# A change to a kernel

A Trainium2 kernel in raw Bass. Each change is traced through the code before it is run; then its result is given, and at the end why.

## The inputs

The reference program's inputs, by name, type and shape:

~~~text
L0_attn_hidden: float32 [16, 256, 128]
L0_attn_W_ctrl: float32 [128, 864]
L0_attn_b_ctrl: float32 [864]
L0_attn_W_block: float32 [64, 2, 2]
L0_attn_qconv_w: float32 [128, 4]
L0_attn_kconv_w: float32 [128, 4]
L0_attn_vconv_w: float32 [128, 4]
L0_attn_rms_m_w: float32 [8]
L0_attn_rms_v_w: float32 [128]
L0_attn_W_out: float32 [256, 128]
L0_attn_b_out: float32 [128]
L0_ffn_w_gate: float32 [352, 128]
L0_ffn_w_up: float32 [352, 128]
L0_ffn_w_down: float32 [128, 352]
~~~

## The kernel

This version passes the check below. Parts that the changes do not touch are left out, as marked.

~~~python
import concourse.bass as bass
from concourse import mybir
from contextlib import ExitStack
NB, NT, D = 16, 256, 128
NH, HD = 16, 8
# ... lines 6 to 11 stand in the diff
NG = NTOK // 128
QB = 16
HH = 8
LO = D // HH
NZ = 6
# ... lines 17 to 19 left out
def build(nc, hidden, wcols, bcols, conv_rows, conv_cols, wblk, wffn_gate, wffn_up, wffn_down,
# ... lines 21 to 23 left out
    MUL, ADD, SUB = ALU.mult, ALU.add, ALU.subtract
    with ExitStack() as ctx:
# ... lines 26 to 33 left out
        ident = sb("ident", [128, 128])
# ... lines 35 to 38 left out
        W_UG, W_ANG, W_CAND, W_Q, W_AB, W_OG = 0, 128, 256, 384, 768, 800
# ... lines 40 to 55 left out
        HID = [sb(f"HID{p}", [128, NG * F]) for p in range(2)]
        HM = sb("HM", [128, NG * F])
        wq_src = HID[1][:, 0:NWQ]
        PQ = sb("PQ", [128, 2, NM, 128])
# ... lines 60 to 68 left out
        XN = [sb(f"XN{p}", [128, NG, 128]) for p in range(2)]
# ... lines 70 to 72 left out
        XH, XM = sb("XH", [128, 512]), sb("XM", [128, 512])
# ... lines 74 to 76 left out
        h_s = sb("h_s", [128, 4, NG * F // QB])
        HQT = [sb(f"HQT{i}", [128, 3, 128]) for i in range(2)]
# ... lines 79 to 83 left out
        XNT = [sb(f"XNT{p}", [128, NB, CT]) for p in range(2)]
# ... lines 85 to 88 left out
        OC = sb("OC", [128, 2, NTOK])
        VSQ = V2
        LB = [sb(f"LB{p}", [128, LO, NZ, CT]) for p in range(2)]
        ABL = [sb(f"ABL{p}", [128, 4, CT]) for p in range(2)]
        SQ = sb("SQ", [128, LO, 2 * CT])
        ss, sr = sb("ss", [128, 2, 2 * CT]), sb("sr", [128, 2, 2 * CT])
        QK = [sb(f"QK{p}", [128, LO, 2, CT]) for p in range(2)]
        PR = sb("PR", [128, 2, LO, NM])
        CQ = sb("CQ", [128, 2, 2, NM])
        BC = [sb(f"BC{p}", [128, 2, 2, NM]) for p in range(2)]
        GA = [sb(f"GA{p}", [128, 2, NM]) for p in range(2)]
        A1B0 = sb("A1B0", [128, 2, NM])
        T1, T2 = sb("T1", [128, LO, NM]), sb("T2", [128, LO, NM])
        KH = [sb(f"KH{p}", [128, NM, 2, LO]) for p in range(2)]
        S = sb("S", [128, 2 * NM + 1, 2, HD, HD])
        MP = sb("MP", [128, 2, LO, HD])
        PD = sb("PD", [128, 2, 2, HD])
        DT = [sb(f"DT{p}", [128, NM, 2, LO]) for p in range(2)]
        OP = sb("OP", [128, 2, 128])
        OS = sb("OS", [128, 128])
        VP = sb("VP", [128, LO, 3])
        R = sb("R", [128, 2, NM, LO])
        TD = sb("TD", [128, NM, LO])
        RS = SQ[:, :, :].rearrange("q l t -> q (l t)")[:, 0:2 * NM * LO]
        rm, rq = sb("rm", [128, 64]), sb("rq", [128, 64])
        RO = [sb(f"RO{p}", [128, LO, CT]) for p in range(2)]
        VH = [sb(f"VH{p}", [128, HH, 3, CT]) for p in range(2)]
# ... lines 116 to 121 stand in the diff
            "wt_transposed", "wt_copied"))
        x_in, xr_in, z_st, ro_st, oc_in, out_st = (sem(n) for n in (
            "x_loaded", "residual_loaded", "z_stored", "reads_stored", "outs_loaded", "out_stored"))
# ... lines 125 to 131 stand in the diff
        block = ctx.enter_context(nc.Block())
        def num(ch):
            return 2 * ch[0] + ch[1]
        def move(ch, d):
            return ch[0] + (ch[1] + d) // 2, (ch[1] + d) % 2
        def past(value):
            return not isinstance(value, int) or value > 0
        def counts(eng, *values):
            return [x if isinstance(x, int) else eng.snap(eng.to_reg(x)) for x in values]
        def steps_of(eng, ch):
            start = num(ch) * CT if isinstance(ch[0], int) else (num(ch) * CT) % NT
            return bass.ds(start if isinstance(start, int) else eng.snap(eng.to_reg(start), min_val=0, max_val=NT - CT), CT)
        def run_chunks(eng, before, body, after):
# ... lines 145 to 147 left out
            with eng.Fori(1, NC // 2 - 1) as i:
                body((i, 0), None)
                body((i, 1), None)
            for c in (NC - 2, NC - 1):
                body((c // 2, c % 2), c)
            after()
        def has(c, d):
            return c is None or 0 <= c + d < NC
        def bcast(ap, axis, n):
            shape = list(ap.shape)
            shape.insert(axis, n)
            return ap.unsqueeze(axis).broadcast_to(shape)
# ... lines 160 to 162 left out
        def _(sp):
# ... lines 164 to 177 left out
            def store_rest(ch):
# ... lines 179 to 181 left out
                sp.wait_ge(s["f_evac"], n_f_evac)
                sp.wait_ge(s["rc_done"], n_rc_done)
# ... lines 184 to 189 left out
            def load_qkv(ch):
# ... lines 191 to 193 left out
                if past(n_state):
                    sp.wait_ge(s["state"], n_state)
                if past(n_vec):
                    sp.wait_ge(s["vec"], n_vec)
                if past(n_prepb):
                    sp.wait_ge(s["prepb"], n_prepb)
                sp.dma_start(LB[p][:, :, 0:3, :].rearrange("q l n t -> q l (n t)"),
                             zscr[p, 0].rearrange("b (h l) n t -> (b h) l (n t)", l=LO)).then_inc(lb_qkv[p], 16)
            def load_rest(ch):
# ... lines 203 to 205 left out
                sp.dma_start(LB[p][:, :, 3:6, :].rearrange("q l n t -> q l (n t)"),
                             zscr[p, 1].rearrange("b (h l) n t -> (b h) l (n t)", l=LO)).then_inc(lb_in[p], 16)
# ... lines 208 to 221 left out
            def relay_reads(ch):
                (k, p), c = ch, num(ch)
                n_reads, n_ro_st, n_fin_m = counts(sp, 6 * c + 6, 16 * c + 16, c)
                sp.wait_ge(s["reads"], n_reads)
# ... lines 226 to 253 left out
            def body(ch, c):
                nxt, nxt2, prv, prv2 = move(ch, 1), move(ch, 2), move(ch, -1), move(ch, -2)
# ... lines 256 to 273 left out
            def after():
                last = (NC // 2 - 1, 1)
# ... lines 276 to 281 left out
        def _(pool):
            g = nc.gpsimd
            def quant_scaled(src, xh, rs, blocks, semaphore, value):
                return g.tensor_tensor(xh.rearrange("q (n b) -> q n b", b=QB), src.rearrange("q (n b) -> q n b", b=QB),
                                       bcast(rs, 2, QB), MUL).then_inc(semaphore, 1)
            def quant_round(xh, xm, sc, dsem, dval, psem, base, n):
                pool.wait_ge(dsem, dval)
                g.tensor_tensor(xh, xh, xm, ADD).then_inc(psem, 1)
                pool.wait_ge(psem, base + 2)
                g.tensor_tensor(xh, xh, xm, SUB).then_inc(psem, 1)
# ... lines 292 to 298 left out
            def x_round(ch):
                c = num(ch)
                quant_round(XH[:, :], XM[:, :], None, s["qxd"], 6 * c + 6, s["qxp"], 4 * c, 512)
                g.tensor_tensor(XH[:, :].rearrange("q (n b) -> q n b", b=QB), XH[:, :].rearrange("q (n b) -> q n b", b=QB),
                                bcast(xq_s[:, 1, :], 2, QB), MUL).then_inc(s["qxp"], 1)
            def h_scaled(ch):
                c = num(ch)
                pool.wait_ge(s["qhd"], 6 * c + 4)
                quant_scaled(HID[ch[1]][:, :], HID[ch[1]][:, :], h_s[:, 3, :], 88, s["qhp"], 0)
            def h_round(ch):
                c = num(ch)
                quant_round(HID[ch[1]][:, :], HM[:, :], None, s["qhd"], 6 * c + 6, s["qhp"], 4 * c, NG * F)
                g.tensor_tensor(HID[ch[1]][:, :].rearrange("q (n b) -> q n b", b=QB), HID[ch[1]][:, :].rearrange("q (n b) -> q n b", b=QB),
                                bcast(h_s[:, 1, :], 2, QB), MUL).then_inc(s["qhp"], 1)
# ... lines 313 to 322 left out
            def prepb_norm(ch):
                c, p = num(ch), ch[1]
                base = 14 * c
                pool.wait_ge(s["ri_ready"], c + 1)
                if past(NM * (c - 1)):
                    pool.wait_ge(s["state"], NM * (c - 1))
                if past(6 * (c - 2) + 4):
                    pool.wait_ge(s["reads"], 6 * (c - 2) + 4)
                lb = LB[p][:, :, 0:2, :].rearrange("q (h i) n t -> q h i (n t)", i=HD)
                g.tensor_tensor(QK[p][:, :, :, :].rearrange("q (h i) n t -> q h i (n t)", i=HD), lb,
                                bcast(sr[:, :, :], 2, HD), MUL).then_inc(s["prepb"], 1)
                pool.wait_ge(s["prepb"], base + 1)
                if past(c):
                    pool.wait_ge(s["cq_ready"], c)
                qk = QK[p]
                g.tensor_tensor(PR[:, 0], odd(qk, 0, 1), even(qk, 0, 1), MUL).then_inc(s["prepb"], 1)
                g.tensor_tensor(PR[:, 1], even(qk, 0, 0), even(qk, 0, 1), MUL).then_inc(s["prepb"], 1)
            def prepb_pair(ch):
# ... lines 341 to 346 left out
                st = s["prepb"]
                g.tensor_tensor(GA[p][:, :, :], a0, a1, MUL).then_inc(st, 1)
                g.tensor_tensor(A1B0[:, :, :], a1, b0, MUL).then_inc(st, 1)
                pool.wait_ge(s["cq_ready"], c + 1)
                g.tensor_tensor(BC[p][:, :, :, :], CQ[:, :, :, :], bcast(b0, 1, 2), MUL).then_inc(st, 1)
# ... lines 352 to 354 left out
                kh = KH[p][:, :, :, :].rearrange("q m x (h i) -> q x h i m", i=HD)
                bc = BC[p][:, 0]
# ... lines 357 to 361 left out
                pool.wait_ge(st, base + 10)
                g.tensor_tensor(k1, k1, T1[:, :, :], SUB).then_inc(st, 1)
                g.tensor_tensor(heads(T2[:, :, :]), heads(v0), coef(bc), MUL).then_inc(st, 1)
                pool.wait_ge(st, base + 12)
                g.tensor_tensor(v1, v1, T2[:, :, :], SUB).then_inc(st, 1)
# ... lines 367 to 378 stand in the diff
                if past(2 * c):
                    pool.wait_ge(s["rd_red"], 2 * c)
                reads_times(ch, 1, 0, NM, NM * p + 1)
            def reads_even(ch):
# ... lines 383 to 391 stand in the diff
                if past(16 * c):
                    pool.wait_ge(ro_st, 16 * c)
                for x in range(2):
                    g.tensor_tensor(RO[p][:, :, x:CT:2].rearrange("q (h j) m -> q m h j", j=HD),
                                    R[:, x].rearrange("q m (h j) -> q m h j", j=HD),
                                    bcast(rq[:, x * 32:x * 32 + 32].rearrange("q (m h) -> q m h", h=2), 3, HD),
                                    MUL).then_inc(s["reads"], 1)
            def angle_rest(ch):
# ... lines 400 to 403 left out
                g.tensor_tensor(YA[:, :], YA[:, :], YN[:, :], SUB).then_inc(s["f_ready"], 1)
            def ret_cand(ch):
# ... lines 406 to 409 left out
                g.tensor_tensor(Z[:, 5, :], RET[:, :], CAND[:, :], MUL).then_inc(s["rc_done"], 1)
# ... lines 411 to 417 left out
            def finish(ch):
                (k, p), c = ch, num(ch)
                pool.wait_ge(s["sm"], c + 2)
# ... lines 421 to 424 left out
                g.tensor_tensor(SM[:, :], SM[:, :], XR[:, :, :].rearrange("q g d -> q (g d)"), ADD)\
                    .then_inc(s["out_ready"], 1)
            def before():
                g.memset(wq_src[:, 0:768], 0.0).then_inc(cst, 1)
                g.memset(ident[:, :], 0.0).then_inc(cst, 1)
# ... lines 430 to 434 left out
                g.memset(S[:, 2 * NM:2 * NM + 1], 0.0).then_inc(cst, 1)
# ... lines 436 to 438 left out
                for buffer, free in ((SM, out_st), (V2, s["sm"]), (XR[:, :, :].rearrange("q g d -> q (g d)"), s["out_ready"])):
                    g.memset(buffer[:, :], 0.0).then_inc(free, 64 if free is out_st else 1)
# ... lines 441 to 444 left out
                g.tensor_tensor(wq_h[:, :].rearrange("q (n b) -> q n b", b=QB), wq_src[:, :].rearrange("q (n b) -> q n b", b=QB),
                                bcast(wq_s[:, 3, :], 2, QB), MUL).then_inc(cact, 1)
                pool.wait_ge(cvd, 6)
                g.tensor_tensor(wq_h[:, :], wq_h[:, :], wq_m[:, :], ADD).then_inc(cact, 1)
                pool.wait_ge(cact, 2)
                g.tensor_tensor(wq_h[:, :], wq_h[:, :], wq_m[:, :], SUB).then_inc(cact, 1)
                pool.wait_ge(cact, 3)
                g.tensor_tensor(wq_src[:, :].rearrange("q (n b) -> q n b", b=QB), wq_h[:, :].rearrange("q (n b) -> q n b", b=QB),
                                bcast(wq_s[:, 1, :], 2, QB), MUL).then_inc(cact, 1)
# ... lines 454 to 457 left out
            def body(ch, c):
                nxt, nxt2, prv, prv2 = move(ch, 1), move(ch, 2), move(ch, -1), move(ch, -2)
                if c == 0:
                    angle_rest(nxt)
                if has(c, -1):
                    reads_odd(prv)
# ... lines 464 to 467 left out
                if has(c, -1):
                    h_round(prv)
                if has(c, -1):
                    reads_even(prv)
# ... lines 472 to 479 left out
                if has(c, -1):
                    reads_norm(prv)
                if has(c, 2):
                    ret_cand(nxt2)
# ... lines 484 to 493 stand in the diff
                finish(last)
            run_chunks(pool, before, body, after)
        @block.scalar
        def _(act):
# ... lines 498 to 509 left out
            def ln_normal(ch):
# ... lines 511 to 516 left out
                for t in range(NG):
                    a.activation(XN[p][:, t, :], X[:, t, :], ACT.Identity, bias=ln_sd[p][:, t, 2:3],
                                 scale=ln_sd[p][:, t, 1:2]).then_inc(s["xn_ready"], 1)
            def copy_xnt(ch):
# ... lines 521 to 524 left out
                a.activation(XNT[p][:, :, :], PJ[0][:, :].rearrange("q (b t) -> q b t", t=CT), ACT.Copy)\
# ... lines 526 to 539 left out
            def evac_cand(ch):
                c = num(ch)
                act.wait_ge(s["pj_done"], 10 * c + 3)
                if past(c):
                    act.wait_ge(s["rc_done"], c)
                a.activation(CAND[:, :], PJ[0][:, :], ACT.Silu, bias=b_all[:, 2:3]).then_inc(s["pj_evac"], 1)
# ... lines 546 to 552 left out
            def sine(ch):
# ... lines 554 to 557 left out
                a.activation(YA[:, :], YA[:, :], ACT.Sin, scale=6.283185).then_inc(s["sc_ready"], 1)
            def evac_gates(ch):
                (k, p), c = ch, num(ch)
                act.wait_ge(s["pj_done"], 10 * c + 7)
                if past(2 * c):
                    act.wait_ge(s["f_evac"], 2 * c)
                if past(c):
                    act.wait_ge(s["rc_done"], c)
                a.activation(UPD[:, :], PJ[0][:, :], ACT.Sigmoid, bias=b_all[:, 0:1])
                a.activation(RET[:, :], PJ[0][:, :], ACT.Sigmoid, bias=neg_bug[:, :], scale=-1.0).then_inc(s["pj_evac"], 1)
# ... lines 568 to 570 left out
                a.activation(AB[:, :], PJ[1][0:32, :], ACT.Sigmoid, bias=b_all[0:32, 6:7]).then_inc(s["pj_evac"], 1)
# ... lines 572 to 577 left out
            def squares(ch):
                (k, p), c = ch, num(ch)
                act.wait_ge(lb_qkv[p], 16 * k + 16)
                if past(c):
                    act.wait_ge(s["ss_ready"], c)
                if past(c - 2):
                    act.wait_ge(s["rms_sum"], c - 2)
                a.activation(SQ[:, :, :], LB[p][:, :, 0:2, :].rearrange("q l n t -> q l (n t)"), ACT.Square)\
                    .then_inc(s["sq_ready"], 1)
            def norms_sqrt(ch):
                c = num(ch)
                act.wait_ge(s["ss_ready"], c + 1)
                if past(14 * (c - 1) + 1):
                    act.wait_ge(s["prepb"], 14 * (c - 1) + 1)
                a.activation(sr[:, :, :], ss[:, :, :], ACT.Sqrt, bias=eps[:, 1:2]).then_inc(s["st_ready"], 1)
            def copy_xqt(ch):
# ... lines 594 to 597 left out
                a.activation(XQT[:, :], XT_B[:, :], ACT.Copy).then_inc(s["xqt"], 1)
# ... lines 599 to 604 left out
            def copy_ht(ch, t):
                c = num(ch)
                act.wait_ge(s["ht_tr"], NG * c + t + 1)
                if past(NG * c + t - 1):
                    act.wait_ge(s["dn"], NG * c + t - 1)
                a.activation(HQT[t % 2][:, 0:2, :], HT_B[:, 0:256].rearrange("q (n d) -> q n d", d=128), ACT.Copy)
                a.activation(HQT[t % 2][0:F - 256, 2, :], HT_B[0:F - 256, 256:384], ACT.Copy).then_inc(s["ht"], 1)
            def silu_down(ch):
                c = num(ch)
                act.wait_ge(s["dn"], NG * c + NG)
# ... lines 615 to 634 stand in the diff
                c = num(ch)
                act.wait_ge(s["rms_sum"], c + 1)
                if past(6 * c):
                    act.wait_ge(s["reads"], 6 * c)
                a.activation(rq[:, :], rm[:, :], ACT.Sqrt, bias=eps[:, 2:3]).then_inc(s["rms_sd"], 1)
            def vec_square(ch):
                (k, p), c = ch, num(ch)
                act.wait_ge(ov_in, 16 * c + 16)
                act.wait_ge(s["sm"], c + 1)
                a.activation(VSQ[:, :], OC[:, 1, :], ACT.Square, scale=D ** -0.5).then_inc(s["vsq"], 1)
            def vec_sqrt(ch):
                c = num(ch)
                act.wait_ge(s["fin_v"], c + 1)
                a.activation(v_s[:, 0, :], VV, ACT.Sqrt, bias=eps[:, 2:3]).then_inc(s["vsd"], 1)
            def vec_scale(ch):
                c = num(ch)
                act.wait_ge(s["vinv"], c + 1)
                act.wait_ge(s["sm"], c + 1)
                for t in range(NG):
                    ins = a.activation(V2[:, t * 128:(t + 1) * 128], V_B[:, t * 128:(t + 1) * 128], ACT.Copy,
                                       scale=v_s[:, 1, t:t + 1])
                ins.then_inc(s["v2"], 1)
# ... lines 657 to 663 left out
            def before():
# ... lines 665 to 691 left out
                for n in range(2):
                    act.wait_ge(wt_tr, n + 1)
                    a.activation(w_gu[:, n, :], (GATE_B, UP_B)[n][:, 0:F], ACT.Copy).then_inc(wt_ev, 1)
                act.wait_ge(wt_tr, 3)
                a.activation(w_dn[:, 0:2, :], XT_B[:, 0:256].rearrange("q (n d) -> q n d", d=128), ACT.Copy)
                a.activation(w_dn[0:F - 256, 2, :], XT_B[0:F - 256, 256:384], ACT.Copy).then_inc(wt_ev, 1)
            def body(ch, c):
                nxt, nxt2, prv, prv2 = move(ch, 1), move(ch, 2), move(ch, -1), move(ch, -2)
# ... lines 700 to 720 left out
                if has(c, -2):
                    vec_square(prv2)
                    vec_sqrt(prv2)
                    vec_scale(prv2)
# ... lines 725 to 732 left out
                if has(c, -1):
                    reads_square(prv)
# ... lines 735 to 737 left out
                if has(c, -1):
                    reads_sqrt(prv)
                if has(c, 2):
                    evac_gates(nxt2)
                if has(c, -1):
                    for t in range(NG):
                        copy_ht(prv, t)
                    silu_down(prv)
                if has(c, -2):
# ... lines 747 to 763 stand in the diff
                vec_scale(last)
                store_out(last)
                act.wait_ge(out_st, 64 * NC + 64)
            run_chunks(act, before, body, after)
        @block.vector
        def _(dve):
# ... lines 770 to 786 left out
            def quant_scale(src, q, ds, base):
                v.tensor_reduce(q[:, 0, :], src.rearrange("q (n b) -> q n b", b=QB), AX.X, ALU.max,
# ... lines 789 to 810 left out
            def h_scale(ch):
                c = num(ch)
                dve.wait_ge(s["hmul"], NG * c + NG)
                if past(4 * c):
                    dve.wait_ge(s["qhp"], 4 * c)
                quant_scale(HID[ch[1]][:, :], h_s, s["qhd"], 6 * c)
            def h_magic(ch):
# ... lines 818 to 832 stand in the diff
                if past(NG * (c - 1)):
                    dve.wait_ge(s["ht_tr"], NG * (c - 1))
                v.tensor_tensor(HID[ch[1]][:, t * F:(t + 1) * F], SG[t % 2][:, :], UP_B[:, 0:F], MUL).then_inc(s["hmul"], 1)
            def sumsq(ch):
                c = num(ch)
                dve.wait_ge(s["sq_ready"], c + 1)
                if past(c):
                    dve.wait_ge(s["st_ready"], c)
                v.tensor_reduce(ss[:, :, :], SQ[:, :, :].rearrange("q (h i) t -> q h t i", i=HD), AX.X, ADD)\
                    .then_inc(s["ss_ready"], 1)
            def inv_norms(ch):
                c = num(ch)
                dve.wait_ge(s["st_ready"], c + 1)
                v.reciprocal(sr[:, :, :], sr[:, :, :]).then_inc(s["ri_ready"], 1)
            def pair_dots(ch):
                c = num(ch)
                dve.wait_ge(s["prepb"], 14 * c + 3)
                if past(14 * (c - 1) + 6):
                    dve.wait_ge(s["prepb"], 14 * (c - 1) + 6)
                v.tensor_reduce(CQ[:, :, :, :].rearrange("q x h m -> q (x h) m"),
                                PR[:, :, :, :].rearrange("q x (h i) m -> q (x h) m i", i=HD), AX.X, ADD)\
                    .then_inc(s["cq_ready"], 1)
            def angle_round(ch):
# ... lines 856 to 859 left out
                v.tensor_scalar(YN[:, :], YA[:, :], ROUND_INT, ROUND_INT, ADD, SUB).then_inc(s["n_ready"], 1)
            def rotations(ch):
# ... lines 862 to 865 left out
                for f in range(2):
                    dve.wait_ge(s["pj_done"], 10 * c + 9 + f)
                    v.tensor_tensor(Z[:, 3 + f, :], PJ[f][:, :], UPD[:, :], MUL).then_inc(s["f_evac"], 1)
# ... lines 869 to 879 left out
            def vec_inv(ch):
                c = num(ch)
                dve.wait_ge(s["vsd"], c + 1)
                v.reciprocal(v_s[:, 1, :], v_s[:, 0, :]).then_inc(s["vinv"], 1)
            def final_sum(ch):
# ... lines 885 to 888 left out
                v.tensor_tensor(SM[:, :], M_B[:, :], V2[:, :], ADD).then_inc(s["sm"], 1)
            def vec_step(ch, t, part):
                (k, p), c = ch, num(ch)
                n = CT * c + t
                if part == 0:
# ... lines 894 to 896 left out
                    v.tensor_tensor(VP[:, :, :].rearrange("q (g e) f -> q g e f", e=2),
                                    LB[p][:, :, 3:6, t].rearrange("q (g e) f -> q g e f", e=2),
                                    bcast(prev, 2, 2), MUL).then_inc(s["vprod"], 1)
# ... lines 900 to 903 left out
            def pair_step(ch, m, fill):
# ... lines 905 to 907 left out
                slot = 2 * NM if (p == 0 and m == 0) else NM * p + m
                t0 = 2 * m
                if past(n):
                    dve.wait_ge(s["state"], n)
                state = bcast(S[:, slot].rearrange("q h i j -> q (h i) j"), 1, 2)
                v.tensor_tensor(MP[:, :, :, :], state, bcast(qk[:, :, 1, t0:t0 + 2].rearrange("q l t -> q t l"), 3, HD),
                                MUL).then_inc(s["prod"], 1)
                vec_step(ch, t0, 0)
                dve.wait_ge(s["prod"], n + 1)
                v.tensor_reduce(PD[:, :, :, :].rearrange("q x h j -> q (x h) j"),
                                MP[:, :, :, :].rearrange("q x (h i) j -> q (x h) j i", i=HD), AX.X, ADD)\
                    .then_inc(s["pred"], 1)
                vec_step(ch, t0, 1)
                dve.wait_ge(s["pred"], n + 1)
                v.tensor_tensor(DT[p][:, m, :, :], lb[:, :, 2, t0:t0 + 2].rearrange("q l t -> q t l"),
                                PD[:, :, :, :].rearrange("q x h j -> q x (h j)"), SUB).then_inc(s["delta"], 1)
                fill(m)
                dve.wait_ge(s["delta"], n + 1)
                v.tensor_tensor(OP[:, :, :].rearrange("q x (h i j) -> q (x h) i j", i=HD, j=HD),
                                bcast(KH[p][:, m, :, :].rearrange("q x (h i) -> q (x h) i", i=HD), 3, HD),
                                bcast(DT[p][:, m, :, :].rearrange("q x (h j) -> q (x h) j", j=HD), 2, HD), MUL)\
                    .then_inc(s["outer"], 1)
                vec_step(ch, t0 + 1, 0)
                dve.wait_ge(s["outer"], n + 1)
                v.tensor_tensor(OS[:, :], OP[:, 0, :], OP[:, 1, :], ADD).then_inc(s["osum"], 1)
                vec_step(ch, t0 + 1, 1)
                dve.wait_ge(s["osum"], n + 1)
                if m == NM - 1:
                    if past(7 * (c - 1) + 3):
                        dve.wait_ge(s["reads"], 6 * (c - 1) + 3)
                for hl in range(2):
                    ins = v.scalar_tensor_tensor(S[:, NM * p + m + 1, hl].rearrange("q i j -> q (i j)"),
                                                 S[:, slot, hl].rearrange("q i j -> q (i j)"), GA[p][:, hl, m:m + 1],
                                                 OS[:, hl * 64:(hl + 1) * 64], MUL, ADD)
                ins.then_inc(s["state"], 1)
            def before():
# ... lines 944 to 948 left out
                v.tensor_scalar(ang_bias[0:64, :], b_all[0:64, 1:2], 1.0 / TWO_PI, 0.25, MUL, ADD)
# ... lines 950 to 952 left out
                for n in range(QKV):
                    v.tensor_tensor(w_tap[:, n], bcast(w_all[:, W_Q + 128 * n:W_Q + 128 * n + 128], 1, TAPS), conv_row[:, n], MUL)
                v.tensor_copy(tap_sum[:, :, 3], conv_col[:, :, 3]).then_inc(cact_d, 1)
                for j in (2, 1, 0):
                    dve.wait_ge(cact_d, 3 - j)
                    v.tensor_tensor(tap_sum[:, :, j], tap_sum[:, :, j + 1], conv_col[:, :, j], ADD).then_inc(cact_d, 1)
                dve.wait_ge(cact_d, 4)
                v.tensor_tensor(conv_bias[:, :, :], tap_sum[:, :, :], bcast(b_all[:, 3:6], 2, TAPS), MUL)
                v.tensor_scalar(neg_bug[:, :], b_all[:, 0:1], -1.0, None, MUL)
                v.tensor_tensor(half[:, :], ident[:, 0:64], ident[:, 64:128], ADD).then_inc(cact_d, 1)
# ... lines 963 to 967 left out
                for n in range(2):
                    ins = v.tensor_scalar(w_os[:, n, :], w_o[:, n, :], rms_cols[:, n:n + 1], None, MUL)
                ins.then_inc(cv, 1)
# ... lines 971 to 976 left out
                dve.wait_ge(cact, 1)
                quant_magic(wq_h[:, :], wq_m[:, :], cvd, 0)
                angle_round((0, 0))
                rotations((0, 0))
                sumsq((0, 0))
# ... lines 982 to 990 stand in the diff
                        if m == 0:
                            angle_round(nxt)
                        if m == 3:
                            rotations(nxt)
                    if m == 0 and has(c, 2):
# ... lines 996 to 1004 left out
                        if m == 5:
                            angle_round(nxt2)
                        if m == 14:
                            rotations(nxt2)
# ... lines 1009 to 1036 stand in the diff
                for m in range(NM):
# ... lines 1038 to 1045 stand in the diff
                vec_inv(last)
                final_sum(last)
            run_chunks(dve, before, body, after)
        @block.tensor
        def _(pe):
            mm, tr = nc.tensor.matmul, nc.tensor.transpose
            def turn(c, u):
                if u < 2:
                    if past(2 * c - 1 + u):
                        pe.wait_ge(s["f_evac"], 2 * c - 1 + u)
# ... lines 1056 to 1059 left out
            def transpose_xn(ch):
# ... lines 1061 to 1063 left out
                for t in range(NG):
                    ins = tr(PJ[0][:, t * 128:(t + 1) * 128], XN[p][:, t, :], ident[:, :])
                ins.then_inc(s["pj_done"], 1)
            def project(ch, u, col, first=False):
# ... lines 1068 to 1071 left out
                if col < 0:
                    o = PJ[u % 2][:, :].rearrange("q (b t) -> q b t", t=CT)
                    mm(o, w_tap[:, u - 3, TAPS - 1, :], XNT[p][:, :, :], start=True, stop=False)
                    for j in range(TAPS - 1):
                        back, w = TAPS - 1 - j, w_tap[:, u - 3, j, :]
                        if not first:
                            mm(o[:, :, 0:back], w, XNT[1 - p][:, :, CT - back:], start=False, stop=False)
                        ins = mm(o[:, :, back:], w, XNT[p][:, :, 0:CT - back], start=False, stop=(j == TAPS - 2))
                else:
                    w = 32 if col == W_AB else 128
                    ins = mm(PJ[u % 2][0:w, :].rearrange("q (b t) -> q b t", t=CT), w_all[:, col:col + w],
                             XNT[p][:, :, :], start=True, stop=True)
                ins.then_inc(s["pj_done"], 1)
            def rotate(ch):
                c = num(ch)
                for f in range(2):
                    turn(c, 8 + f)
                    pe.wait_ge(s["sc_ready"], c + 1)
                    mm(PJ[f][:, :], w_rot[:, f].rearrange("q g e -> q (g e)"), YA[:, :], start=True, stop=True)\
                        .then_inc(s["pj_done"], 1)
            def transpose_xq(ch):
# ... lines 1093 to 1096 left out
                for t in range(NG):
                    ins = tr(XT_B[:, t * 128:(t + 1) * 128], XH[:, t * 128:(t + 1) * 128], ident[:, :])
                ins.then_inc(s["xq_tr"], 1)
            def reads_sum(ch, x):
                c = num(ch)
                if x == 0:
                    pe.wait_ge(s["xqt"], min(c + 2, NC) if isinstance(c, int) else c + 2)
                elif past(NG * c):
                    pe.wait_ge(s["ht"], NG * c)
                pe.wait_ge(s["reads"], 6 * c + (1 if x else 4))
                o = R_B[x]
                for i in range(HD):
                    pq = PQ[:, x].rearrange("q m (h i j) -> q m h i j", i=HD, j=HD)[:, :, :, i, :]
                    ins = mm(o.rearrange("q (m h j) -> q m h j", h=2, j=HD), ident[:, :], pq, start=(i == 0),
                             stop=(i == HD - 1 and x == 1))
# ... lines 1112 to 1117 stand in the diff
                if past(NG * c + t):
                    pe.wait_ge(s["sg"], NG * c + t)
                mm(GATE_B[:, 0:F], XQT[:, t * 128:(t + 1) * 128], w_gu[:, 0, :], start=True, stop=True)
                if past(NG * c + t):
                    pe.wait_ge(s["hmul"], NG * c + t)
                mm(UP_B[:, 0:F], XQT[:, t * 128:(t + 1) * 128], w_gu[:, 1, :], start=True, stop=True)\
                    .then_inc(s["gu"], 1)
            def down(ch, t):
                c = num(ch)
                if t == 0:
# ... lines 1128 to 1134 stand in the diff
                    if past(NG * c + t):
                        pe.wait_ge(s["ht"], NG * c + t)
                    for n in range(3):
                        w = min(128, F - 128 * n)
                        ins = tr(HT_B[0:w, n * 128:(n + 1) * 128], HID[ch[1]][:, t * F + 128 * n:t * F + 128 * n + w], ident[:, :])
                    ins.then_inc(s["ht_tr"], 1)
                if t > 0:
                    u = t - 1
                    pe.wait_ge(s["ht"], NG * c + u + 1)
                    for n in range(3):
                        w = min(128, F - 128 * n)
                        ins = mm(V_B[:, u * 128:(u + 1) * 128], HQT[u % 2][0:w, n, :], w_dn[0:w, n, :],
                                 start=(n == 0), stop=(n == 2))
                    ins.then_inc(s["dn"], 1)
            def out_gate(ch):
                c, p = num(ch), ch[1]
                if past(c - 1):
                    pe.wait_ge(s["sm"], c - 1)
                for t in range(NG):
                    o = M_B[:, t * 128:(t + 1) * 128]
                    mm(o, ones_row[:, :], bog_row[:, :], start=True, stop=False)
                    ins = mm(o, XNT[p][:, 4 * t:4 * t + 4, :].rearrange("q b t -> q (b t)"), w_all[:, W_OG:W_OG + 128], start=False, stop=True)
                ins.then_inc(s["og"], 1)
            def final_reads(ch):
                c = num(ch)
                pe.wait_ge(oc_in, 16 * c + 16)
                pe.wait_ge(s["gt"], min(c + 3, NC) if isinstance(c, int) else c + 3)
                for t in range(NG):
                    o = M_B[:, t * 128:(t + 1) * 128]
                    mm(o, ones_row[:, :], bout_row[:, :], start=True, stop=False)
                    ins = mm(o, OC[:, 0, t * 128:(t + 1) * 128], w_os[:, 0, :], start=False, stop=True)
                ins.then_inc(s["fin_m"], 1)
            def final_vec(ch):
# ... lines 1168 to 1174 stand in the diff
                for t in range(NG):
                    ins = mm(VV[:, t:t + 1], VSQ[:, t * 128:(t + 1) * 128], ones_col[:, :], start=True, stop=True)
                ins.then_inc(s["fin_v"], 1)
            def before():
                pe.wait_ge(cst, 12)
# ... lines 1180 to 1192 left out
                for n in range(2):
                    for t in range(3):
                        w = min(128, F - 128 * t)
                        ins = tr((GATE_B, UP_B)[n][:, 128 * t:128 * t + w],
                                 wq_src[0:w, (3 * n + t) * 128:(3 * n + t + 1) * 128], ident[0:w, 0:w])
                    ins.then_inc(wt_tr, 1)
                for t in range(3):
                    w = min(128, F - 128 * t)
                    ins = tr(XT_B[0:w, 128 * t:128 * t + 128], wq_src[:, 768 + 128 * t:768 + 128 * t + w], ident[:, :])
                ins.then_inc(wt_tr, 1)
            def body(ch, c):
                nxt, nxt2, prv, prv2 = move(ch, 1), move(ch, 2), move(ch, -1), move(ch, -2)
# ... lines 1205 to 1209 left out
                if has(c, -1):
                    reads_sum(prv, 1)
# ... lines 1212 to 1218 left out
                if has(c, -2):
                    final_reads(prv2)
                    final_vec(prv2)
                for t in range(1, NG):
# ... lines 1223 to 1225 left out
                    if t == 2 and has(c, -1):
                        reads_sum(prv, 0)
# ... lines 1228 to 1232 left out
                if has(c, -1):
                    down(prv, 0)
                    down(prv, 1)
                if has(c, 2):
                    rotate(nxt2)
# ... lines 1238 to 1252 stand in the diff
    import numpy as np
    import concourse.bacc as bacc
    from concourse.bass_utils import run_bass_kernel_spmd as run
    pre = "L0_attn_"
    x = np.ascontiguousarray(inputs[pre + "hidden"])
# ... lines 1258 to 1292 left out
~~~

## The check

Each version is built for the chip and then run in the instruction-level simulator with its race detector on. The run must end, and the outputs must be finite and agree with the reference within bounds. A version can fail by a data race, a semaphore race, a deadlock, NaN or inf, wrong values, a read of memory that it has not written, or a refusal by the build. The simulator fills memory that was never written with NaN and refuses most reads of bytes that still belong to an earlier tile. The race detector takes semaphore waits and drains, with what follows from them, as order. Queue order serves between TensorE's matmuls and transposes, except in the row-tile case below; on another engine it does not order a compute instruction's write after an earlier compute instruction's read, whatever the distance. It also counts as data races, when nothing orders them, two engines on one PSUM bank and 32-partition quadrant, reads included; two matmuls from different row tiles of one tiling mode into one bank and quadrant; and two Pool instructions in which different Q7 cores both read or both write the same 16 partitions, the cores being counted from each operand's start partition. A wait on an engine's compute instruction covers its earlier compute instructions. Most reads of SBUF or PSUM bytes last written under another tensor's name are refused, padding included.

## Change 1, to the kernel above

~~~diff
--- before.py
+++ after.py
@@ -6,6 +6,7 @@
 F = 352
 TAPS = 4
 CT = 32
+EARLY = 12
 NC = NT // CT
 NM = CT // 2
 NTOK = NB * CT
@@ -116,6 +117,7 @@
         PJ = [bank("PJ0"), bank("PJ1")]
         XT_B, GATE_B, UP_B, HT_B, M_B, V_B = (bank(n) for n in ("XT_B", "GATE_B", "UP_B", "HT_B", "M_B", "V_B"))
         R_B = [XT_B[:, 0:256], HT_B[:, 0:256]]
+        R_LAST = [PJ[0][:, 0:256], PJ[1][:, 0:256]]
         VV = HT_B[:, 400:400 + NG]
         w_in, wc_in, wf_in, cst, cv, cvd, cact, cact_d, wt_tr, wt_ev = (sem(n) for n in (
             "weights_loaded", "conv_weights_loaded", "ffn_weights_loaded", "consts_set", "weights_ready", "weights_scaled", "weights_rounded", "setup_steps",
@@ -125,7 +127,7 @@
         lb_qkv, lb_in = two("relaid_qkv_loaded"), two("relaid_rest_loaded")
         zq_st, vo_st, ov_in = sem("z_qkv_stored"), sem("vec_stored"), sem("vec_outs_loaded")
         names = ("ln_stats ln_aggr ln_std ln_rstd xn_ready pj_done pj_evac f_evac n_ready f_ready sc_ready "
-                 "rc_done sq_ready ss_ready st_ready ri_ready prepb cq_ready prod pred delta outer osum state gs "
+                 "rc_done sq_ready ss_ready st_ready ri_ready prepb cq_ready reads_early prod pred delta outer osum state gs "
                  "vprod vec reads rd_red r_odd rsq rms_sum rms_sd rms_inv vsq fin_m fin_v vsd vinv v2 sm outsum out_ready "
                  "qxd qxp xq_tr xqt gu sg hmul qhd qhp ht_tr ht dn gl gg og gt").split()
         s = {n: sem(n) for n in names}
@@ -367,12 +369,17 @@
                 g.tensor_tensor(heads(q0), heads(q0), coef(a0), MUL).then_inc(st, 1)
             def state_slot(p, m):
                 return 2 * NM if (p == 0 and m == 0) else NM * p + m
-            def reads_times(ch, x, m0, m1, slot):
+            def reads_times(ch, x, m0, m1, slot, done=s["reads"]):
                 p, n = ch[1], m1 - m0
                 q = (even if x == 0 else odd)(QK[p], 0, 0)
                 g.tensor_tensor(PQ[:, x, m0:m1, :].rearrange("q m (l j) -> q m l j", j=HD),
                                 S[:, slot:slot + n].rearrange("q m h i j -> q m (h i) j"),
-                                bcast(q[:, :, m0:m1].rearrange("q l m -> q m l"), 3, HD), MUL).then_inc(s["reads"], 1)
+                                bcast(q[:, :, m0:m1].rearrange("q l m -> q m l"), 3, HD), MUL).then_inc(done, 1)
+            def own_delta(ch, m0, m1, done, n):
+                p = ch[1]
+                g.tensor_tensor(TD[:, m0:m1, :].rearrange("q m (h j) -> q m h j", j=HD),
+                                DT[p][:, m0:m1, 0, :].rearrange("q m (h j) -> q m h j", j=HD),
+                                bcast(BC[p][:, 1, :, m0:m1].rearrange("q h m -> q m h"), 3, HD), MUL).then_inc(done, n)
             def reads_odd(ch):
                 c, p = num(ch), ch[1]
                 pool.wait_ge(s["state"], NM * c + NM)
@@ -383,9 +390,22 @@
                 c, p = num(ch), ch[1]
                 reads_times(ch, 0, 0, 1, state_slot(p, 0))
                 reads_times(ch, 0, 1, NM, NM * p + 1)
-                g.tensor_tensor(TD[:, :, :].rearrange("q m (h j) -> q m h j", j=HD),
-                                DT[p][:, :, 0, :].rearrange("q m (h j) -> q m h j", j=HD),
-                                bcast(BC[p][:, 1].rearrange("q h m -> q m h"), 3, HD), MUL).then_inc(s["reads"], 1)
+                own_delta(ch, 0, NM, s["reads"], 1)
+            def early_odd(ch):
+                c, p = num(ch), ch[1]
+                pool.wait_ge(s["state"], NM * c + EARLY)
+                pool.wait_ge(s["rd_red"], 2 * c)
+                reads_times(ch, 1, 0, EARLY, NM * p + 1, s["reads_early"])
+            def early_even(ch):
+                p = ch[1]
+                reads_times(ch, 0, 0, EARLY, NM * p, s["reads_early"])
+                own_delta(ch, 0, EARLY, s["reads_early"], 1)
+            def late_reads(ch):
+                c, p = num(ch), ch[1]
+                pool.wait_ge(s["state"], NM * c + NM)
+                reads_times(ch, 1, EARLY, NM, NM * p + 1 + EARLY)
+                reads_times(ch, 0, EARLY, NM, NM * p + EARLY)
+                own_delta(ch, EARLY, NM, s["reads"], 2)
             def reads_norm(ch):
                 (k, p), c = ch, num(ch)
                 pool.wait_ge(s["rms_inv"], c + 1)
@@ -484,10 +504,13 @@
                 h_scaled(ch)
                 if has(c, -1):
                     gates(prv)
+                if c == NC - 1:
+                    early_odd(ch)
+                    h_round(ch)
+                    early_even(ch)
             def after():
                 last = (NC // 2 - 1, 1)
-                reads_odd(last)
-                reads_even(last)
+                late_reads(last)
                 finish((NC // 2 - 1, 0))
                 reads_norm(last)
                 gates(last)
@@ -615,20 +638,21 @@
                 if past(c):
                     act.wait_ge(s["gg"], c)
                 a.activation(GL[:, :], V_B[:, :], ACT.Silu).then_inc(s["gl"], 1)
-            def reads_odd(ch):
+            def reads_odd(ch, banks=R_B):
                 c = num(ch)
                 act.wait_ge(s["rd_red"], 2 * c + 1)
                 if past(6 * c):
                     act.wait_ge(s["reads"], 6 * c)
-                a.activation(R[:, 1].rearrange("q m l -> q (m l)"), R_B[1], ACT.Copy).then_inc(s["r_odd"], 1)
-            def reads_square(ch):
+                a.activation(R[:, 1].rearrange("q m l -> q (m l)"), banks[1], ACT.Copy).then_inc(s["r_odd"], 1)
+            def reads_square(ch, banks=R_B):
                 c = num(ch)
                 act.wait_ge(s["rd_red"], 2 * c + 2)
                 if past(c):
                     act.wait_ge(s["rms_sum"], c)
                 act.wait_ge(s["ss_ready"], min(c + 3, NC) if isinstance(c, int) else c + 3)
-                a.activation(R[:, 0].rearrange("q m l -> q (m l)"), R_B[0], ACT.Copy)
-                a.activation(RS[:, 0:256], R_B[0], ACT.Square, scale=HD ** -0.5)
+                a.activation(R[:, 0].rearrange("q m l -> q (m l)"), banks[0], ACT.Copy)
+                a.activation(RS[:, 0:256], banks[0], ACT.Square, scale=HD ** -0.5)
+                act.wait_ge(s["r_odd"], c + 1)
                 a.activation(RS[:, 256:512], R[:, 1].rearrange("q m l -> q (m l)"), ACT.Square, scale=HD ** -0.5)\
                     .then_inc(s["rsq"], 1)
             def reads_sqrt(ch):
@@ -747,17 +771,18 @@
                     store_out(prv2)
                 if has(c, 1):
                     out_gate(nxt)
+                if c == NC - 1:
+                    vec_square(prv)
+                    vec_sqrt(prv)
+                    vec_scale(prv)
+                    for t in range(NG):
+                        copy_ht(ch, t)
+                    silu_down(ch)
             def after():
                 last, last2 = (NC // 2 - 1, 1), (NC // 2 - 1, 0)
-                reads_odd(last)
-                vec_square(last2)
-                vec_sqrt(last2)
-                vec_scale(last2)
-                reads_square(last)
+                reads_odd(last, R_LAST)
+                reads_square(last, R_LAST)
                 reads_sqrt(last)
-                for t in range(NG):
-                    copy_ht(last, t)
-                silu_down(last)
                 store_out(last2)
                 vec_square(last)
                 vec_sqrt(last)
@@ -818,15 +843,6 @@
                 c = num(ch)
                 dve.wait_ge(s["qhp"], 4 * c + 1)
                 quant_magic(HID[ch[1]][:, :], HM[:, :], s["qhd"], 6 * c)
-            def h_round(ch):
-                (k, p), c = ch, num(ch)
-                for n, (op, factor) in enumerate(((ADD, HM[:, :]), (SUB, HM[:, :]), (MUL, bcast(h_s[:, 1, :], 2, QB)))):
-                    dve.wait_ge(s["qhd"], 6 * c + 6)
-                    dve.wait_ge(s["qhp"], 4 * c + 1 + n)
-                    h = HID[p][:, :]
-                    if op is MUL:
-                        h = h.rearrange("q (n b) -> q n b", b=QB)
-                    v.tensor_tensor(h, h, factor, op).then_inc(s["qhp"], 1)
             def h_mul(ch, t):
                 c = num(ch)
                 dve.wait_ge(s["sg"], NG * c + t + 1)
@@ -982,9 +998,12 @@
                 inv_norms((0, 0))
                 pair_dots((0, 0))
             H_MUL = (6, 9, 10, 12)
+            H_MUL_LAST = (5, 7, 8, 9)
             def body(ch, c):
                 (k, p) = ch
                 nxt, nxt2, prv, prv2 = move(ch, 1), move(ch, 2), move(ch, -1), move(ch, -2)
+                end = c == NC - 1
+                h_muls = H_MUL_LAST if end else H_MUL
                 dve.wait_ge(lb_in[p], 32 * k + 32)
                 def fill(m):
                     if c == 0:
@@ -1009,28 +1028,30 @@
                     if m == 1:
                         x_magic(ch)
                     if has(c, -2):
-                        if m == 7:
+                        if m == (6 if end else 7):
                             vec_inv(prv2)
-                        if m == 8:
+                        if m == (7 if end else 8):
                             final_sum(prv2)
                     if has(c, 1):
                         if m == (4 if c == 0 else 3):
                             sumsq(nxt)
                         if m == (7 if c == 0 else 5):
                             inv_norms(nxt)
-                    if m in H_MUL:
-                        h_mul(ch, H_MUL.index(m))
+                    if m in h_muls:
+                        h_mul(ch, h_muls.index(m))
                     if m == 9 and has(c, 1):
                         pair_dots(nxt)
-                    if m == 13:
+                    if m == (10 if end else 13):
                         h_scale(ch)
                     if has(c, -1):
                         if m == 11:
                             reads_meansq(prv)
-                        if m == 13:
+                        if m == (12 if end else 13):
                             reads_inv(prv)
-                    if m == 15:
+                    if m == (13 if end else 15):
                         h_magic(ch)
+                    if end and m == 14:
+                        vec_inv(prv)
                 dve.wait_ge(s["prepb"], 14 * num(ch) + 14)
                 if past(16 * (num(ch) - 1)):
                     dve.wait_ge(vo_st, 16 * (num(ch) - 1))
@@ -1038,8 +1059,6 @@
                     pair_step(ch, m, fill)
             def after():
                 last, last2 = (NC // 2 - 1, 1), (NC // 2 - 1, 0)
-                h_round(last)
-                vec_inv(last2)
                 final_sum(last2)
                 reads_meansq(last)
                 reads_inv(last)
@@ -1112,6 +1131,22 @@
                 if x == 0:
                     ins = mm(o, ident[:, :], TD[:, :, :].rearrange("q m l -> q (m l)"), start=False, stop=True)
                 ins.then_inc(s["rd_red"], 1)
+            def reads_sum_last(ch, x, m0, m1):
+                c = num(ch)
+                if m0 == 0:
+                    pe.wait_ge(s["f_evac"], 2 * NC)
+                    pe.wait_ge(s["reads_early"], 1 if x else 3)
+                else:
+                    pe.wait_ge(s["reads"], 6 * c + (1 if x else 4))
+                o = R_LAST[x][:, m0 * LO:m1 * LO]
+                for i in range(HD):
+                    pq = PQ[:, x, m0:m1].rearrange("q m (h i j) -> q m h i j", i=HD, j=HD)[:, :, :, i, :]
+                    ins = mm(o.rearrange("q (m h j) -> q m h j", h=2, j=HD), ident[:, :], pq, start=(i == 0),
+                             stop=(i == HD - 1 and x == 1))
+                if x == 0:
+                    ins = mm(o, ident[:, :], TD[:, m0:m1, :].rearrange("q m l -> q (m l)"), start=False, stop=True)
+                if m1 == NM:
+                    ins.then_inc(s["rd_red"], 1)
             def gate_up(ch, t):
                 c = num(ch)
                 pe.wait_ge(s["xqt"], c + 1)
@@ -1128,7 +1163,7 @@
                     pe.wait_ge(s["qhp"], 4 * c + 4)
                     if past(c):
                         pe.wait_ge(s["vsd"], c)
-                    pe.wait_ge(s["r_odd"], c + 1)
+                    pe.wait_ge(s["r_odd"], min(c + 1, NC - 1) if isinstance(c, int) else c + 1)
                     if past(c):
                         pe.wait_ge(s["v2"], c)
                 if t < NG:
@@ -1168,7 +1203,7 @@
                 c = num(ch)
                 pe.wait_ge(s["gl"], c + 1)
                 pe.wait_ge(s["vsq"], c + 1)
-                pe.wait_ge(s["r_odd"], min(c + 2, NC) if isinstance(c, int) else c + 2)
+                pe.wait_ge(s["r_odd"], min(c + 2, NC - 1) if isinstance(c, int) else c + 2)
                 pe.wait_ge(s["ht"], NG * (c + 1))
                 for t in range(NG):
                     mm(V_B[:, t * 128:(t + 1) * 128], OC[:, 1, t * 128:(t + 1) * 128], w_os[:, 1, :], start=True, stop=True)
@@ -1238,15 +1273,20 @@
                 if has(c, -1):
                     for t in range(2, NG + 1):
                         down(prv, t)
+                if c == NC - 1:
+                    final_vec(prv)
+                    pe.wait_ge(s["sm"], NC - 1)
+                    final_reads(prv)
+                    reads_sum_last(ch, 1, 0, EARLY)
+                    for t in range(NG + 1):
+                        down(ch, t)
+                    reads_sum_last(ch, 0, 0, EARLY)
             def after():
                 last = (NC // 2 - 1, 1)
-                reads_sum(last, 1)
-                final_reads((NC // 2 - 1, 0))
-                final_vec((NC // 2 - 1, 0))
-                reads_sum(last, 0)
-                for t in range(NG + 1):
-                    down(last, t)
+                for x in (1, 0):
+                    reads_sum_last(last, x, EARLY, NM)
                 final_vec(last)
+                pe.wait_ge(s["sm"], NC)
                 final_reads(last)
             run_chunks(pe, before, body, after)
 def kernel(**inputs):
~~~

### Trace

1. Hunks in order.
   - `EARLY = 12`; NC=8, NM=16, NG=4, LO=16.
   - `R_LAST` views columns 0:256 of PJ0/PJ1; new semaphore `reads_early`.
   - Pool: `reads_times` takes a semaphore; `own_delta` is split out; new `early_odd`, `early_even`, `late_reads`. The tail of body 7 runs early_odd, h_round, early_even; `after` runs late_reads.
   - ACT: `banks` argument, a new `r_odd` wait. vec_square/sqrt/scale(6), copy_ht(7), silu_down(7) move into body 7.
   - DVE: its `h_round` is removed; fill slots are earlier in the last chunk; vec_inv(6) moves to m=14.
   - PE: `reads_sum_last`; `r_odd` waits capped at 7; final_vec(6), final_reads(6), down(7) move into body 7; new `sm` waits.

2. Names and loops. In the Fori c is None, so `c == NC - 1` and `end` are false there. `min(c + 1, NC - 1) if isinstance(c, int)` is guarded; down(6) still asks for r_odd 7, its old value. `done=s["reads"]` is evaluated after `s` exists. No SBUF tensor is added.

3. Counts on `reads`. Before chunk 7's part: 42. late_reads gives 43, 44, then `own_delta(..., 2)` gives 46 = 6c+4. reads_norm adds 2, reaching 48, which relay_reads(7) asks for (6c+6). PE's late sums wait for 43 and 46. Early work counts only on `reads_early`: 1, 2, 3; PE waits 1 and 3. Both have Pool as sole incrementer, so no wait can be met by a foreign increment.

4. Is early state written? `early_odd` waits state 112+12=124, so steps m=0..11 are done. Odd reads slots 17..28; even reads 16..27. Slot 16 comes from chunk 6, m=15. DVE later writes slots 29..32 only, disjoint. DT[:,0:12] is written before each state step on DVE, so the same wait covers it. QK and BC from Pool itself: DVE waited `prepb` 14c+14 before the first pair step, so state 124 orders them as well. Late: state 128, slots 29..32 and 28..31, four each; shapes match.

5. Does early Pool work overwrite PQ or TD still being read for chunk 6? `pool.wait_ge(s["rd_red"], 2 * c)` is 14, meaning both sums of chunk 6 are complete, TD included. The late writes touch m 12:16, while PE's early sums read m 0:12: disjoint contiguous pieces. That question ends with the 14.

6. PSUM: PJ banks. Rotation is units 8 and 9, the last to use PJ0 and PJ1; each is read on DVE with an f_evac increment, two per chunk, so 16 means all eight chunks. PE waits f_evac 2*NC=16; ACT's earlier PJ reads precede through the unit turns. out_gate uses M_B, not PJ.

7. PSUM: flags. Early x=1 is complete in columns 0:192 of PJ1 before late x=1 starts in 192:256. `start` clears bits of the whole 2 KiB bank, not data, as the Trainium skill's PSUM page states, so the finished sums stay. PJ0's early group ends with the TD matmul before late x=0 starts; no group is open across another's start. rd_red rises only at m1 == NM: 15, then 16. ACT reads PJ1 at 15 while PE writes PJ0, a different bank; PJ0 at 16, after which PE leaves both alone.

8. ACT R and RS. R[:,1] is written then read on ACT; the new `act.wait_ge(s["r_odd"], c + 1)` orders it, and reads_odd precedes reads_square on the queue, so it cannot block. R's old reader on Pool is reads_norm(6), covered by reads 42.

9. h_round on Pool. qhp: h_scaled 29, ADD 30, SUB 31, MUL 32. quant_round waits qhd 48 and qhp base+2=30. Lines 292 to 298 (the wait before MUL, if any) are left out; the same helper served Pool h_round(prv). down(7,0) waits qhp 32. DVE's removed waits were qhd 48 and qhp 29..31; Pool carries qhd itself. HM for chunk 7 is written at m=13 after qhp 29, past h_round(6)'s reads.

10. HT_B, VV, V_B for chunk 6. final_vec(6) waits gl 7, vsq 7, r_odd min(8,7)=7, ht 28: ACT has finished with R_B[1], HT_B and V_B. down(7,0) waits vsd 7 (VV read), v2 7 (V_B read), ht 28, r_odd 7. Chunk 7's odd reads are now in PJ1, so the cap at 7 matches the real contents. final_vec(7) needs gl 8, ht 32. Chunk 7's odd reads share no bank with HT_B, VV or V_B.

11. M_B and V2. sm starts at 1 by memset, so final_sum(5) gives 7 and final_sum(6) gives 8. final_reads(6) follows `pe.wait_ge(s["sm"], NC - 1)`=7; gt is min(9,8)=8. final_reads(7) follows 8. vec_square(6) and vec_scale(6) wait sm 7 before writing V2, vec_square(7) waits 8. GL: silu_down(7) waits gg 7, from gates(6), which precedes on Pool. v_s[:,0] is rewritten after vinv 6 was awaited earlier on ACT; v_s[:,1] is rewritten after vsd 7, which follows vec_scale(5).

12. Deadlock, DVE schedule. Chunk 7: h_mul at 5,7,8,9, vec_inv(5) 6, final_sum(5) 7, h_scale 10, meansq(6) 11, inv(6) 12, h_magic 13, vec_inv(6) 14. h_mul 3 now precedes meansq; could its `sg` follow reads_sqrt on ACT? The printed ACT lines from reads_sqrt to the body's end hold no gate activation, so the gates lie before it. gate_up(7,3) needs hmul through t=2, at m=8. h_magic at 13 needs Pool's h_scaled; if that lies behind reads_norm(6), it needs reads_inv at 12, earlier: fine.

13. Deadlock, m=14. vec_inv(6) needs vsd 7 ← fin_v 7 ← PE final_vec(6) ← gl 7 and vsq 7 ← ACT silu_down(6), store_out(5), vec_square(6) ← ov_in 112. finish(5) needs sm 7, at m=7. None of these needs state 127 or 128. SP's order for the vector load of chunk 6 (lines 256 to 281) is left out; the printed lines show no cycle. DVE's m=15 needs reads 39 only.

14. Deadlock, tails. Pool early_odd needs m=11; h_round(7) needs m=13. ACT vec_scale(6) needs m=14, then copy_ht(7) ← down(7) ← qhp 32, v2 7. PE reaches down(7) after final_reads(6) (oc_in 112 ← reads 42, fin_m 6) and the early odd sum. early_even waits for nothing new. In `after`: late sums ← late_reads ← state 128; DVE final_sum(6) ← fin_m 7 and v2 7, both from body 7; then rms steps, finish(6) ← sm 8, reads_norm. The chain is acyclic.

15. Weighing. No certain fault appears. The riskiest new access is the PE write of PJ0/PJ1 as R_LAST, closed by `pe.wait_ge(s["f_evac"], 2 * NC)`; the early overwrite of PQ and TD is closed by rd_red 14. The remaining doubt is SP's hidden order against the DVE stall at m=14. The forecast is that the version passes.

Verdict before the run: it passes the check (chance of passing: 80 in 100).

### Result

The version passed the check.

## Why change 1 passed

A near version failed with a data race:

~~~text
RaceCondition: Single-core race (core 0)
READ(R) without proper synchronization with prior op WRITE(R) which is Activation instruction #407, but this READ is only synchronized with Activation instructions through #405.
Prior Instruction I-1983 : ACT Activation wait:S[reads]>=42 out=[dt.float32@R_set+256:[[512, 128], [1, 256]]] in=[dt.float32@PJ1_set:[[512, 128], [1, 256]], 0, 1, 0] func=ActivationFunctionType.Copy  update:S[r_odd]++1
Current Instruction I-1989 : ACT Activation out=[dt.float32@SQ_set+256:[[1024, 128], [1, 256]]] in=[dt.float32@R_set+256:[[512, 128], [1, 256]], 0, 0.3535533905932738, 0] func=ActivationFunctionType.Square  update:S[rsq]++1
~~~

From that version to this one:

~~~diff
--- before.py
+++ after.py
@@ -653,4 +653,5 @@
                 a.activation(R[:, 0].rearrange("q m l -> q (m l)"), banks[0], ACT.Copy)
                 a.activation(RS[:, 0:256], banks[0], ACT.Square, scale=HD ** -0.5)
+                act.wait_ge(s["r_odd"], c + 1)
                 a.activation(RS[:, 256:512], R[:, 1].rearrange("q m l -> q (m l)"), ACT.Square, scale=HD ** -0.5)\
                     .then_inc(s["rsq"], 1)
~~~

The easiest break is on ACT in `after`: `reads_odd(last, R_LAST)` writes `R[:, 1]`, and the last `Square` in `reads_square` reads it. Queue order does not make that read safe for the detector. In this version `act.wait_ge(s["r_odd"], c + 1)` asks for 8, the increment attached to that write.

The passing kernel had no such wait in `reads_square`. For the last chunk, PE supplied the order: `final_vec` for chunk 6 waited for `r_odd` at `min(c + 2, NC)` = 8, and only then came `reads_sum(last, 0)`. So ACT's wait for `rd_red` 16 implied that the write was complete. The change caps that wait at `NC - 1` = 7 and moves `final_vec(prv)` into the body, so `rd_red` 16 now follows from the two late sums alone and says nothing of `r_odd` 8.

The near version lacks only the added line. Its message names the pair: I-1983, the Copy from `PJ1_set` after `reads>=42`, and I-1989, the Square of `R_set+256`, synchronized only through #405 while the write is #407. The deciding rule is the message's. The Trainium skill's Vector engine page likewise says that a same-engine read after write needs a semaphore or the like, with a stale ScalarE accumulator output among its measurements; this exact ACT pair on a chip is not run.

The trace in hindsight. Step 8 decided it: the new `r_odd` wait orders the read of `R[:, 1]`, and the producer is ahead on the same queue, so the wait cannot block. The step does not say which order the change removed. Step 10 checks the cap at 7 only for what `R_B` holds, not for the `r_odd` 8 that `rd_red` 16 used to carry. Step 15 ranked the `R_LAST` bank write as riskiest, while the near version's run shows the `R` read to be fragile. Step 9 rested partly on the unprinted `quant_round` tail, step 6 on the unprinted rest of `turn`, and step 13 on SP's unprinted order. The pass settles the open doubt about a stall at m=14 in the simulator.

To carry over. When a wait on one engine is loosened or moved, look for pairs on another engine that were ordered only through it, and check that a same-engine write and later read, here of `R` on ACT, still have a semaphore path between them.
